# Two-layer graph network with attention and routed expert layers

A Trainium2 kernel in raw Bass, and a series of changes to it. Each change is traced through the code, then its result is given.

The kernel counts the edges of a 1250-node graph into an adjacency `AT` by one-hot matmuls, then runs a graph convolution, an eight-head attention, a mixture of experts, a gated SAGE stage and a last feed-forward part. Five engine programs (`sync`, Pool, `scalar`, `vector`, PE) run side by side and meet at named semaphores; `UnitPlan` turns phase and unit numbers into targets for `unit_ready`, `taken_by_vector` and `taken_by_scalar`. In the edge loop DVE fills eight one-hot slots, the PE accumulates packed counts in five PSUM banks, and ACT and DVE copy them to `cnt`, from which DVE splits two fields into `AT`. In the attention loop each iteration `b` handles a pair of heads in 20 steps: scores in banks 0 to 3, transposed probabilities in banks 4 to 6, and the weighted values in two 64-column halves of the first 128 columns of bank 7. Many buffers share SBUF bytes through explicit offsets, so waits also order the reuse of memory.

## The inputs

The reference program's inputs, by name, type and shape:

~~~text
x: float32 [1250, 512]
src: int32 [20000]
dst: int32 [20000]
L0_gnn_W1: float32 [512, 2048]
L0_gnn_b1: float32 [2048]
L0_gnn_W2: float32 [2048, 512]
L0_gnn_b2: float32 [512]
L0_ffn_ln1_g: float32 [512]
L0_ffn_ln1_b: float32 [512]
L0_ffn_Wq: float32 [512, 512]
L0_ffn_bq: float32 [512]
L0_ffn_Wk: float32 [512, 512]
L0_ffn_bk: float32 [512]
L0_ffn_Wv: float32 [512, 512]
L0_ffn_bv: float32 [512]
L0_ffn_Wo: float32 [512, 512]
L0_ffn_bo: float32 [512]
L0_ffn_gate_W: float32 [512, 8]
L0_ffn_gate_b: float32 [8]
L0_ffn_W1: float32 [8, 512, 2048]
L0_ffn_b1: float32 [8, 2048]
L0_ffn_W2: float32 [8, 2048, 512]
L0_ffn_b2: float32 [8, 512]
L1_gnn_gate_W: float32 [512, 4]
L1_gnn_gate_b: float32 [4]
L1_gnn_Wl: float32 [4, 2, 512, 512]
L1_gnn_bl: float32 [4, 2, 512]
L1_gnn_Wr: float32 [4, 2, 512, 512]
L1_ffn_gfc1_w: float32 [512, 512]
L1_ffn_gfc1_b: float32 [512]
L1_ffn_gfc2_w: float32 [8, 512]
L1_ffn_gfc2_b: float32 [8]
L1_ffn_W1: float32 [256, 512]
L1_ffn_b1: float32 [256]
L1_ffn_W2: float32 [512, 256]
L1_ffn_b2: float32 [512]
L1_ffn_ln_g: float32 [512]
L1_ffn_ln_b: float32 [512]
L1_ffn_tv_W1: float32 [8, 256, 512]
L1_ffn_tv_b1: float32 [8, 256]
L1_ffn_tv_W2: float32 [8, 512, 256]
L1_ffn_tv_b2: float32 [8, 512]
L1_ffn_tv_ln_g: float32 [8, 512]
L1_ffn_tv_ln_b: float32 [8, 512]
~~~

## The kernel

This version passes the check below. Parts that the changes do not touch are left out, as marked.

~~~python
from contextlib import ExitStack
import concourse.bass as bass
from concourse import mybir
F32 = mybir.dt.float32
F32R = mybir.dt.float32r
F16 = mybir.dt.float16
I32 = mybir.dt.int32
ALU = mybir.AluOpType
ACT = mybir.ActivationFunctionType
AX = mybir.AxisListType.X
N = 1250
NE = 20000
P = 125
NT = N // P
D = 512
KD = D // 128
FF = 2048
KF = FF // 128
HEADS, HD = 8, 64
EXPERTS = 8
SAGE = 4
MF = 256
KM = MF // 128
EPS = 1e-5
CHUNKS = [(0, 500), (500, 500), (1000, 250)]
TILES_OF = [range(0, 4), range(4, 8), range(8, 10)]
HALF = N // 2
FIELD = 4096.0
GROUP = 32
GROUPS = NE // P // GROUP
PACKED = HALF // P
DCH = 418
NDC = 3
NPAD = DCH * NDC
SLOTS = 8
class UnitPlan:
    def __init__(self, phases):
        self.at, units, v, a = {}, 0, 0, 0
        for name, owners, times in phases:
            self.at[name] = (units, v, a, owners)
            units += len(owners) * times
            v += owners.count("V") * times
            a += owners.count("A") * times
    def ready(self, name, k, i=0):
        units, _, _, owners = self.at[name]
        return i * len(owners) + (units + k + 1)
    def taken(self, name, k, i=0):
        _, v, a, owners = self.at[name]
        return (i * owners.count("V") + (v + owners[:k].count("V")),
                i * owners.count("A") + (a + owners[:k].count("A")))
    def size(self, name):
        return len(self.at[name][3])
def program(nc, t, out, spill, stop=None):
    U = UnitPlan([
        ("degree", "AAAA", 1),
        ("agg1", "V" * 12, 1),
        ("gcn", ("VA" * 8 + "VV") * 5, 1),
        ("agg2", "V" * NT, 1),
        ("xt1", "VA" * 5, 1),
# ... lines 60 to 78 left out
    with ctx:
        def sem(name):
            return ctx.enter_context(nc.semaphore(name))
        PS = ctx.enter_context(nc.psum_tensor("PS", [128, 8, 512], F32))
        BASE = 16512
        TOP = 229344
        def at(name, shape, dt, off):
            size = 2 if dt == F16 else 4
            for s in shape[1:]:
                size *= s
            assert BASE + off + size <= TOP, (name, BASE + off + size - TOP)
            return nc.alloc_sbuf_tensor_at(name, shape, dt, offset=BASE + off), off + (size + 31) // 32 * 32
# ... lines 91 to 98 left out
        rstd, o = at("rstd", [P, NT], F32, o)
        dcol, o = at("dcol", [P, NT], F32, o)
        l0b1, o = at("l0b1", [128, KF], F32, o)
        bq, o = at("bq", [128, KD], F32, o)
        bk, o = at("bk", [128, KD], F32, o)
        b1e, o = at("b1e", [128, EXPERTS, KF], F32, o)
        b1c, o = at("b1c", [128, KF], F32, o)
        gbc, o = at("gbc", [128, EXPERTS], F32, o)
        ga, o = at("ga", [P, NT, EXPERTS], F32, o)
        gc, o = at("gc", [P, NT, SAGE], F32, o)
        gb, o = at("gb", [P, NT, EXPERTS], F32, o)
        wexp, o = at("wexp", [P, NT, EXPERTS], F32, o)
        gs, o = at("gs", [P, 4, NT], F32, o)
# ... lines 112 to 118 left out
        XS, _ = at("XS", [P, NT, D], F32, 6144)
# ... lines 120 to 136 left out
        ZF, _ = at("ZF", [P, NT, D], F32, o2)
# ... lines 138 to 140 left out
        cnthi, _ = at("cnthi", [P, PACKED, DCH], I32, o2)
        cntlo, _ = at("cntlo", [P, PACKED, DCH], I32, o2 + 8384)
        zT, o5 = at("zT", [128, KF, 250], F32, o4)
        zsq, _ = at("zsq", [P, 2, D], F32, o4)
        znr, _ = at("znr", [P, NT, 8], F32, o4 + 4096)
        XNT, o = at("XNT", [128, KD, N], F32, A0)
        O, o = at("O", [P, NT, D], F32, A0)
        XN, o = at("XN", [P, NT, D], F32, o)
        qT, oq = at("qT", [128, KD, N], F32, o)
        OT, _ = at("OT", [128, KD, N], F32, o)
        kT, o = at("kT", [128, KD, N], F32, oq)
        V, o = at("V", [P, NT, D], F32, o)
        Wq, o = at("Wq", [128, KD, D], F32, o)
# ... lines 154 to 214 left out
        names = """unit_ready taken_by_vector taken_by_scalar vector_step scalar_step
            edges_in x_in w1_in w2_in l0b_in xback_in qkvw_in attnb_in wo_in gate_in moeb_in
            w1e_in0 w1e_in1 w2e_in0 w2e_in1 spilled unspilled gate2_in sl_in0 sl_in1 g1_in merge_in tv_in0 tv_in1 tv_in2 tv_in3
            out_stored iota_done ident_done adj_zero onehot_slots onehots_ready counts_by_scalar
            counts_by_vector fields_read adj_ready degree_root dinv_ready
            moments_ready std_ready norm_ready split_hi split_lo h2_hi znorm_sq znorm_sum znorm_root x_ready
            staged_by_vector staged_by_scalar scores_ready rowmax_ready exp_done pt_ready pt_by_vector pt_by_scalar
            pv_ready pv_taken gate_max gate_exp gates_ready wexpT_ready
            bias_added relu_done h1_ready relu2_done row3_ready ghm_ready gate_bc w_merged tail_ready
            const_ready tv_used resid_ready edges_staged bias_staged""".split()
        S = {n: sem(n) for n in names}
        def ready(eng, name, k, i=0):
            eng.wait_ge(S["unit_ready"], U.ready(name, k, i))
        def taken(eng, name, k, i=0):
            v, a = U.taken(name, k, i)
            eng.wait_ge(S["taken_by_vector"], v)
            eng.wait_ge(S["taken_by_scalar"], a)
        def bank(name, k):
            return PS[:, k % 8, :]
        SAGE_V = U.at["sage"][3].count("V")
        block = ctx.enter_context(nc.Block())
        def bcast(v, n=P):
            return v.rearrange("(a d) -> a d", a=1).to_broadcast([n, v.shape[0]])
        def tiles(v):
            return v.rearrange("(t p) d -> p t d", p=P)
        def rows(v):
            return v.rearrange("(k p) n -> p k n", p=128)
        @block.sync
        def _(sp):
# ... lines 244 to 248 left out
            sp.dma_start(bk[:], t["L0_ffn_bk"]).then_inc(S["l0b_in"], 16)
            sp.dma_start(b1e[:], t["L0_ffn_b1"]).then_inc(S["l0b_in"], 16)
            sp.wait_ge(S["adj_ready"], 1)
            sp.dma_start(W1[:], rows(t["L0_gnn_W1"])).then_inc(S["w1_in"], 16)
# ... lines 253 to 256 left out
            sp.dma_start(b2bc[:], bcast(t["L0_gnn_b2"])).then_inc(S["xback_in"], 16)
            sp.dma_start(spill, AT[:].bitcast(F32)).then_inc(S["spilled"], 16)
            ready(sp, "agg2", NT - 1)
            sp.wait_ge(S["x_ready"], NT)
# ... lines 261 to 268 left out
            sp.dma_start(gW[:], rows(t["L0_ffn_gate_W"])).then_inc(S["gate_in"], 16)
            sp.dma_start(gbias[:], bcast(t["L0_ffn_gate_b"])).then_inc(S["gate_in"], 16)
            sp.dma_start(b2e[:], t["L0_ffn_b2"]).then_inc(S["gate_in"], 16)
            with sp.Fori(0, EXPERTS // 2) as i:
                for s in range(2):
                    sp.wait_ge(S["unit_ready"], i * (2 * U.size("moe")) + (U.ready("moe", U.size("moe") - 1) - (2 - s) * U.size("moe")))
                    sp.wait_ge(S["spilled"], 16)
                    w1 = t["L0_ffn_W1"][bass.ds(i * 2 + s, 1)].rearrange("a (k p) n -> p (a k) n", p=128)
                    w2 = t["L0_ffn_W2"][bass.ds(i * 2 + s, 1)].rearrange("a (k p) n -> p (a k) n", p=128)
                    sp.dma_start(W1e[:, s], w1).then_inc(S[f"w1e_in{s}"], 16)
                    sp.dma_start(W2e[:, s], w2).then_inc(S[f"w2e_in{s}"], 16)
            ready(sp, "moe", U.size("moe") - 1, EXPERTS - 1)
            taken(sp, "xt2", 0)
            sp.dma_start(AT[:].bitcast(F32), spill).then_inc(S["unspilled"], 16)
            sp.dma_start(gW2[:], rows(t["L1_gnn_gate_W"])).then_inc(S["gate2_in"], 16)
            sp.dma_start(gbias2[:], bcast(t["L1_gnn_gate_b"])).then_inc(S["gate2_in"], 16)
            sp.wait_ge(S["gates_ready"], 2)
            with sp.Fori(0, SAGE) as i:
                for l in range(2):
                    if l == 0:
                        sp.wait_ge(S["taken_by_vector"], i * SAGE_V + (U.taken("sage", NT)[0] - SAGE_V))
                    else:
                        sp.wait_ge(S["taken_by_vector"], U.taken("sage", 0, i)[0])
                    sp.wait_ge(S["gates_ready"], 2)
                    wl = t["L1_gnn_Wl"][bass.ds(i, 1), l].rearrange("a (k p) n -> p (a k) n", p=128)
                    wr = t["L1_gnn_Wr"][bass.ds(i, 1), l].rearrange("a (k p) n -> p (a k) n", p=128)
                    sp.dma_start(Wsl[:, l], wl).then_inc(S[f"sl_in{l}"], 16)
                    sp.dma_start(Wsr[:, l], wr).then_inc(S[f"sl_in{l}"], 16)
                    sp.dma_start(blbc[:, l], t["L1_gnn_bl"][bass.ds(i, 1), l].to_broadcast([P, D])).then_inc(S[f"sl_in{l}"], 16)
            taken(sp, "xt3", 0)
            ready(sp, "sage", U.size("sage") - 1, SAGE - 1)
# ... lines 300 to 308 left out
            for n in range(2 * EXPERTS):
                e, second = n // 2, n % 2
                if n >= 4:
                    sp.wait_ge(S["tv_used"], n - 3)
                v = t["L1_ffn_tv_W2"][e] if second else t["L1_ffn_tv_W1"][e]
                k = KM if second else KD
# ... lines 315 to 321 left out
        def _(pool):
            pool.iota(iota[:], [[1, NPAD]], base=0, channel_multiplier=0, allow_small_or_imprecise_dtypes=True).then_inc(S["iota_done"], 1)
            pool.iota(idx8[:], [[-1, EXPERTS]], base=EXPERTS, channel_multiplier=0, allow_small_or_imprecise_dtypes=True).then_inc(S["iota_done"], 1)
            pool.memset(ident[:], 0.0).then_inc(S["ident_done"], 1)
            pool.memset(onesr[:].bitcast(F32), 1.0).then_inc(S["ident_done"], 1)
            pool.memset(eps[:], EPS).then_inc(S["ident_done"], 1)
            pool.wait_ge(S["ident_done"], 3)
            pool.affine_select(out=ident[:], in_=ident[:], compare_op=ALU.not_equal, fill=1.0, base=0,
                               pattern=[[-1, 128]], channel_multiplier=1).then_inc(S["ident_done"], 1)
            pool.memset(AT[:].bitcast(F32), 0.0).then_inc(S["adj_zero"], 1)
            pool.wait_ge(S["attnb_in"], 64)
            ready(pool, "xt1", NT - 1)
            for i in range(NT):
                pool.tensor_tensor(XN[:, i], XN[:, i], bobc[:], ALU.add).then_inc(S["resid_ready"], 1)
        def pt_out_scalar(act, b, i):
            act.wait_ge(S["pt_ready"], b * 60 + (3 * i + 2))
            act.wait_ge(S["pv_ready"], b * 20 + max(0, i - 1))
            act.activation(PT[:, i % 2, 4:8, :], PS[0:P, 4 + (3 * i + 1) % 3, 0:500].rearrange("p (k n) -> p k n", n=P),
                           ACT.Copy).then_inc(S["pt_by_scalar"], 1)
        @block.scalar
        def _(act):
            TV, TA = S["taken_by_vector"], S["taken_by_scalar"]
            def root(k):
                act.wait_ge(S["moments_ready"], NT * (k + 1))
                if k:
                    act.wait_ge(S["std_ready"], k)
                act.activation(std[:], mv[:, :, 1], ACT.Sqrt, bias=eps[0:P, :]).then_inc(S["std_ready"], 1)
            act.wait_ge(S["ident_done"], 4)
            root(0)
            with act.Fori(0, GROUPS) as g:
                for j in range(NDC):
                    act.wait_ge(S["onehot_slots"], g * (NDC * GROUP) + (SLOTS + (j + 1) * GROUP))
                    act.wait_ge(S["fields_read"], g * NDC + j)
                    for r in range(3):
                        ins = act.activation(cnt[:, r], PS[0:P, r, 0:DCH], ACT.Copy)
                    ins.then_inc(S["counts_by_scalar"], 1)
            for k in range(3):
                ready(act, "degree", k)
                act.activation(rowbc[:, k * DCH:(k + 1) * DCH], bank("degree", k)[:, 0:DCH], ACT.Sqrt).then_inc(TA, 1)
            ready(act, "degree", 3)
            act.activation(dcol[:], bank("degree", 3)[0:P, 0:2 * NT].rearrange("p (t a) -> p t a", a=2)[:, :, 0], ACT.Sqrt).then_inc(TA, 1)
            for i in range(NT):
                act.wait_ge(S["norm_ready"], i + 1)
                act.activation(XH[:, i], XS[:, i], ACT.Copy).then_inc(S["split_hi"], 1)
            act.wait_ge(S["l0b_in"], 64)
            for c in range(5):
                for f in range(1, KF, 2):
                    k = 18 * c + f
                    ready(act, "gcn", k)
                    act.activation(zT[:, f], bank("gcn", k)[:, 0:250], ACT.Relu, bias=l0b1[:, f:f + 1]).then_inc(TA, 1)
                for i in range(2):
                    k, tt = 18 * c + KF + i, 2 * c + i
                    ready(act, "gcn", k)
                    act.activation(XH[:, tt], bank("gcn", k)[0:P, :], ACT.Copy, scale=dcol[:, tt:tt + 1]).then_inc(S["h2_hi"], 1)
            for i in range(NT):
                taken(act, "agg2", i + 1)
# ... lines 378 to 383 left out
            def transposed(name, dst, stride=P):
                for i in range(1, NT, 2):
                    ready(act, name, i)
                    act.activation(dst[:, :, i * P:(i + 1) * P], bank(name, i)[:, 0:KD * P].rearrange("p (k n) -> p k n", k=KD),
                                   ACT.Copy).then_inc(TA, 1)
            transposed("xt1", XNT)
            for n in range(1, 24, 2):
# ... lines 391 to 393 left out
                if n < 12:
                    act.wait_ge(S["const_ready"], 1)
                    act.activation(qT[:, f, lo:lo + w], bank("qkv", n)[:, 0:w], ACT.Identity, bias=bq[:, f:f + 1], scale=-0.125).then_inc(TA, 1)
                else:
                    act.activation(kT[:, f, lo:lo + w], bank("qkv", n)[:, 0:w], ACT.Identity, bias=bk[:, f:f + 1]).then_inc(TA, 1)
            with act.Fori(0, HEADS // 2) as b:
                act.wait_ge(S["pv_ready"], b * 20)
                taken(act, "qkv", U.size("qkv"))
                for hh in range(2):
                    act.activation(ks[:, hh:hh + 1], kT[64 * hh:64 * hh + 64, bass.ds(b, 1)], ACT.Copy).then_inc(S["staged_by_scalar"], 1)
                for i in range(20):
                    act.wait_ge(S["rowmax_ready"], b * 20 + (i + 1))
                    act.wait_ge(S["pt_ready"], b * 60 + max(0, 3 * (i - 1)))
                    for k, (lo, w) in enumerate(CHUNKS):
                        act.activation(Pr[:, i % 2, lo:lo + w], PS[0:P, (3 * i + k) % 4, 0:w], ACT.Exp, bias=smb[:, i % 2:i % 2 + 1],
                                       scale=-1.0, accum_out=sms[:, i % 2, k:k + 1]).then_inc(S["exp_done"], 1)
                    if i:
                        pt_out_scalar(act, b, i - 1)
                pt_out_scalar(act, b, 19)
            transposed("ot", OT)
            root(2)
            transposed("ht", XNT)
            act.wait_ge(S["gate_max"], 1)
            act.activation(ga[:], ga[:], ACT.Exp).then_inc(S["gate_exp"], 1)
            with act.Fori(0, EXPERTS) as e:
                u = 0
                act.wait_ge(TA, U.taken("moe", 0, e)[1])
                act.wait_ge(S["gates_ready"], 1)
                act.activation(b1c[:], b1e[:, bass.ds(e, 1)].rearrange("p a k -> p (a k)"), ACT.Copy).then_inc(S["bias_staged"], 1)
                act.wait_ge(S["bias_staged"], e + 1)
                for c, (lo, w) in enumerate(CHUNKS):
                    for f in range(KF):
                        ready(act, "moe", u, e)
                        act.activation(hid[:, f, 0:w], bank("moe", u)[:, 0:w], ACT.Gelu_apprx_tanh, bias=b1c[:, f:f + 1]).then_inc(TA, 1)
                        u += 1
                    u += len(TILES_OF[c])
            root(3)
            transposed("xt2", XNT3)
            for i in range(NT):
                act.wait_ge(S["norm_ready"], 3 * NT + i + 1)
                act.activation(HH[:, i], XN3[:, i], ACT.Copy).then_inc(S["split_hi"], 1)
            act.wait_ge(S["gate_max"], 2)
            act.activation(ga[:, :, 0:SAGE], ga[:, :, 0:SAGE], ACT.Exp).then_inc(S["gate_exp"], 1)
            with act.Fori(0, SAGE) as e:
                for i in range(NT):
                    act.wait_ge(S["bias_added"], e * (2 * NT) + (i + 1))
                    act.activation(HH[:, i], bank("sage", i)[0:P, :], ACT.Relu).then_inc(S["relu_done"], 1)
                for c in range(5):
                    for i in range(2):
                        k = NT + 8 * c + 4 + i
                        ready(act, "sage", k, e)
                        act.activation(hTc[:, :, i, :], bank("sage", k)[:, 0:KD * 126].rearrange("p (k n) -> p k n", k=KD), ACT.Copy).then_inc(TA, 1)
                    for i in range(2):
                        k, tt = NT + 8 * c + 6 + i, 2 * c + i
                        act.wait_ge(S["bias_added"], e * (2 * NT) + (NT + tt + 1))
                        act.activation(bank("sage", k)[0:P, :], bank("sage", k)[0:P, :], ACT.Relu).then_inc(S["relu2_done"], 1)
            root(4)
            transposed("xt3", XNT4)
            act.wait_ge(S["g1_in"], 32)
            for n in range(12):
# ... lines 454 to 456 left out
                act.activation(bank("gh", n)[:, 0:w], bank("gh", n)[:, 0:w], ACT.Relu, bias=g1b[:, f:f + 1],
                               accum_out=ghs[:, f, c:c + 1]).then_inc(TA, 1)
            act.wait_ge(S["w_merged"], 1)
            for n in range(6):
                f, c = n // 3, n % 3
                lo, w = CHUNKS[c]
                ready(act, "up", n)
                act.activation(upT[:, f, lo:lo + w], bank("up", n)[:, 0:w], ACT.Relu, bias=m1b[:, f:f + 1]).then_inc(TA, 1)
            root(5)
        @block.vector
        def _(dve):
            TV, TA = S["taken_by_vector"], S["taken_by_scalar"]
            steps = [0]
            def did(ins):
                ins.then_inc(S["vector_step"], 1)
                steps[0] += 1
                return steps[0]
            def own(n, extra=0):
                dve.wait_ge(S["vector_step"], extra + n)
            def moments(i, src):
                own(did(dve.bn_stats(bnst[:, i], src)))
                dve.bn_aggr(mv[:, i], bnst[:, i]).then_inc(S["moments_ready"], 1)
            def inverse(k):
                dve.wait_ge(S["std_ready"], k + 1)
                own(did(dve.reciprocal(rstd[:], std[:])))
            def normalized(i, dst, src):
                return dve.tensor_scalar(dst, src, mv[:, i, 0:1], rstd[:, i:i + 1], ALU.subtract, ALU.mult)
# ... lines 484 to 492 left out
            dve.wait_ge(S["iota_done"], 2)
            dve.wait_ge(S["adj_zero"], 1)
            dve.memset(ohs[:], 0.0).then_inc(S["onehot_slots"], SLOTS)
            def field(n, j, part):
                cols = slice(j * DCH, (j + 1) * DCH)
                if part == 0:
                    dve.wait_ge(S["counts_by_scalar"], n)
                    dve.wait_ge(S["counts_by_vector"], n)
                    dve.tensor_scalar(cnthi[:], cnt[:], 12, None, ALU.arith_shift_right)
                elif part == 1:
                    dve.tensor_scalar(cntlo[:], cnt[:], 4095, None, ALU.bitwise_and).then_inc(S["fields_read"], 1)
                elif part == 2:
                    dve.wait_ge(S["fields_read"], n)
                    dve.tensor_tensor(AT[:, PACKED:NT, cols], AT[:, PACKED:NT, cols].bitcast(F32), cnthi[:], ALU.add)
                else:
                    dve.tensor_tensor(AT[:, 0:PACKED, cols], AT[:, 0:PACKED, cols].bitcast(F32), cntlo[:], ALU.add)
            def counts(n):
                dve.wait_ge(S["onehot_slots"], n * GROUP + SLOTS)
                for r in range(3, PACKED):
                    ins = dve.tensor_copy(cnt[:, r], PS[0:P, r, 0:DCH])
                ins.then_inc(S["counts_by_vector"], 1)
            def onehots(g, first):
                cols = bass.ds(g * GROUP, GROUP)
                if not first:
                    dve.wait_ge(S["onehots_ready"], g * (NDC * GROUP))
                for m, v in enumerate((srcf, srcw, dstf)):
                    ins = dve.tensor_copy(edge[:, m], v[:, cols])
                ins.then_inc(S["edges_staged"], 1)
                dve.wait_ge(S["edges_staged"], g + 1)
                for j in range(NDC):
                    n = g * NDC + j
                    for c in range(GROUP):
                        dve.wait_ge(S["onehot_slots"], g * (NDC * GROUP) + (j * GROUP + c + 1))
                        dve.tensor_scalar(ohs[:, c % SLOTS], iota[:, 0:HALF], edge[:, 0, c:c + 1], edge[:, 1, c:c + 1], ALU.is_equal, ALU.mult)
                        dve.tensor_scalar(ohd[:, c % SLOTS], iota[:, j * DCH:(j + 1) * DCH], edge[:, 2, c:c + 1], None, ALU.is_equal).then_inc(S["onehots_ready"], 1)
                        if first and j == 0:
                            continue
                        if c == SLOTS - 1:
                            counts(n)
                        if c in (8, 12, 16, 20):
                            field(n, (j - 1) % NDC, (c - 8) // 4)
# ... lines 534 to 555 left out
            for k in range(12):
                c, f = k // KD, k % KD
                lo, w = CHUNKS[c]
                ready(dve, "agg1", k)
                dve.tensor_tensor(aggT[:, f, lo:lo + w], bank("agg1", k)[:, 0:w], rowbc[:, lo:lo + w], ALU.mult).then_inc(TV, 1)
            dve.wait_ge(S["l0b_in"], 64)
            dve.tensor_scalar(bq[:], bq[:], -0.125, None, ALU.mult).then_inc(S["const_ready"], 1)
            for c in range(5):
                for f in range(0, KF, 2):
                    k = 18 * c + f
                    ready(dve, "gcn", k)
                    dve.tensor_scalar(zT[:, f], bank("gcn", k)[:, 0:250], l0b1[:, f:f + 1], 0.0, ALU.add, ALU.max).then_inc(TV, 1)
                for i in range(2):
                    k, tt = 18 * c + KF + i, 2 * c + i
# ... lines 570 to 573 left out
            def groupsum(i):
                dve.wait_ge(S["znorm_sq"], i + 1)
                dve.tensor_reduce(znr[:, i], zsq[:, i % 2].rearrange("p (g d) -> p g d", g=8), AX, ALU.add).then_inc(S["znorm_sum"], 1)
# ... lines 577 to 599 left out
            def transposed(name, dst):
                for i in range(0, NT, 2):
                    ready(dve, name, i)
                    dve.tensor_copy(dst[:, :, i * P:(i + 1) * P], bank(name, i)[:, 0:KD * P].rearrange("p (k n) -> p k n", k=KD)).then_inc(TV, 1)
            transposed("xt1", XNT)
            dve.wait_ge(S["const_ready"], 1)
            for n in range(0, 24, 2):
                f, c = (n % 12) // 3, n % 3
                lo, w = CHUNKS[c]
                ready(dve, "qkv", n)
                if n < 12:
                    dve.tensor_scalar(qT[:, f, lo:lo + w], bank("qkv", n)[:, 0:w], -0.125, bq[:, f:f + 1], ALU.mult, ALU.add).then_inc(TV, 1)
                else:
                    dve.tensor_scalar(kT[:, f, lo:lo + w], bank("qkv", n)[:, 0:w], bk[:, f:f + 1], None, ALU.add).then_inc(TV, 1)
            dve.wait_ge(S["attnb_in"], 64)
            for i in range(NT):
                ready(dve, "qkv", 24 + i)
                dve.tensor_tensor(V[:, i], bank("qkv", 24 + i)[0:P, :], bvbc[:], ALU.add).then_inc(TV, 1)
            per = 60
            with dve.Fori(0, HEADS // 2) as b:
                base = steps[0]
                taken(dve, "qkv", U.size("qkv"))
                for hh in range(2):
                    dve.tensor_copy(qs[:, hh:hh + 1], qT[64 * hh:64 * hh + 64, bass.ds(b, 1)]).then_inc(S["staged_by_vector"], 1)
                def rowmax(i):
                    for k, (lo, w) in enumerate(CHUNKS):
                        dve.wait_ge(S["scores_ready"], b * 60 + (3 * i + k + 1))
                        ins = dve.tensor_reduce(smm[:, i % 2, k:k + 1], PS[0:P, (3 * i + k) % 4, 0:w], AX, ALU.min)
                    own(did(ins), b * per)
                    dve.scalar_tensor_tensor(out=smb[:, i % 2:i % 2 + 1], in0=smm[:, i % 2, 0:1], scalar=smm[:, i % 2, 1:2],
                                             in1=smm[:, i % 2, 2:3], op0=ALU.min, op1=ALU.min).then_inc(S["rowmax_ready"], 1)
                def weighted(i):
                    hh, tt = i // NT, i % NT
                    dve.wait_ge(S["pv_ready"], b * 20 + (i + 1))
                    dve.tensor_scalar(O[:, tt, bass.ds(b * 128 + hh * 64, 64)], PS[0:P, 7, 64 * (i % 2):64 * (i % 2) + 64],
                                      smr[:, i % 2:i % 2 + 1], None, ALU.mult).then_inc(S["pv_taken"], 1)
                rowmax(0)
                for i in range(20):
                    if i < 19:
                        rowmax(i + 1)
                    for k in (0, 2):
                        nb = 4 if k == 0 else 2
                        dve.wait_ge(S["pt_ready"], b * 60 + (3 * i + k + 1))
                        dve.wait_ge(S["pv_ready"], b * 20 + max(0, i - 1))
                        dve.tensor_copy(PT[:, i % 2, 4 * k:4 * k + nb, :], PS[0:P, 4 + (3 * i + k) % 3, 0:nb * P].rearrange("p (k n) -> p k n", n=P)).then_inc(S["pt_by_vector"], 1)
                    if i:
                        weighted(i - 1)
                    dve.wait_ge(S["exp_done"], b * 60 + 3 * i + 3)
                    own(did(dve.scalar_tensor_tensor(out=smr[:, 2 + i % 2:3 + i % 2], in0=sms[:, i % 2, 0:1], scalar=sms[:, i % 2, 1:2],
                                                     in1=sms[:, i % 2, 2:3], op0=ALU.add, op1=ALU.add)), b * per)
# ... lines 650 to 653 left out
            transposed("ot", OT)
            dve.wait_ge(S["resid_ready"], NT)
            for i in range(NT):
                ready(dve, "wo", i)
# ... lines 658 to 670 left out
            def over_experts(v, n):
                return v.rearrange("p (t a) -> p t a", a=1).to_broadcast([P, NT, n])
            def first_hot(hot, src, top, n):
                own(did(dve.tensor_reduce(top, src, AX, ALU.max)))
                own(did(dve.tensor_tensor(hot, src, over_experts(top, n), ALU.is_equal)))
                order = idx8[:, 0:n].rearrange("p (a e) -> p a e", a=1).to_broadcast([P, NT, n])
                own(did(dve.tensor_tensor(hot, hot, order, ALU.mult)))
                own(did(dve.tensor_reduce(gs[:, 3], hot, AX, ALU.max)))
                own(did(dve.tensor_tensor(hot, hot, over_experts(gs[:, 3], n), ALU.is_equal)))
            def probabilities(name, bias, n, time):
                g = ga[:, :, 0:n]
                ready(dve, name, 0)
                dve.tensor_tensor(g, bank(name, 0)[0:P, 0:NT * n].rearrange("p (t e) -> p t e", e=n),
                                  bias[:].rearrange("p (a e) -> p a e", a=1).to_broadcast([P, NT, n]), ALU.add).then_inc(TV, 1)
                dve.wait_ge(TV, U.taken(name, 1)[0])
                own(did(dve.tensor_reduce(gs[:, 0], g, AX, ALU.max)))
                dve.tensor_tensor(g, g, over_experts(gs[:, 0], n), ALU.subtract).then_inc(S["gate_max"], 1)
                dve.wait_ge(S["gate_exp"], time)
                own(did(dve.tensor_reduce(gs[:, 1], g, AX, ALU.add)))
                own(did(dve.reciprocal(gs[:, 2], gs[:, 1])))
                own(did(dve.tensor_tensor(g, g, over_experts(gs[:, 2], n), ALU.mult)))
# ... lines 692 to 751 left out
                def low_part(i):
                    dve.wait_ge(S["relu_done"], e * NT + (i + 1))
                    dve.scalar_tensor_tensor(out=HL[:, i], in0=bank("sage", i)[0:P, :], scalar=0.0,
                                             in1=HH[:, i].bitcast(F32), op0=ALU.max, op1=ALU.subtract).then_inc(TV, 1)
# ... lines 756 to 833 left out
        def _(pe):
            UR = S["unit_ready"]
            def free(name, k, i=0):
                if k == 0:
                    taken(pe, name, 0, i)
                elif k >= 8:
                    taken(pe, name, k - 7, i)
            def product(dst, lhs, rhs):
                for n, (a, b) in enumerate(zip(lhs, rhs)):
                    ins = pe.matmul(dst, a, b, start=(n == 0), stop=(n == len(lhs) - 1))
                return ins
            def transposes(name, src, wait, base):
                for i in range(NT):
                    pe.wait_ge(S[wait], base + i + 1)
                    free(name, i)
                    for k in range(KD):
                        ins = pe.transpose(bank(name, i)[:, k * P:(k + 1) * P], src[:, i, k * 128:(k + 1) * 128], ident[0:P, 0:P])
                    ins.then_inc(UR, 1)
            def blocks(m, lo, w):
                return [m[:, k, lo:lo + w] for k in range(m.shape[1])]
            with pe.Fori(0, GROUPS) as g:
                for j in range(NDC):
                    pe.wait_ge(S["counts_by_scalar"], g * NDC + j)
                    for c in range(GROUP):
                        pe.wait_ge(S["onehots_ready"], g * (NDC * GROUP) + (j * GROUP + c + 1))
                        for r in range(PACKED):
                            if c == 0 and r == 3:
                                pe.wait_ge(S["counts_by_vector"], g * NDC + j)
                            ins = pe.matmul(PS[0:P, r, 0:DCH], ohs[:, c % SLOTS, r * P:(r + 1) * P], ohd[:, c % SLOTS],
                                            start=(c == 0), stop=(c == GROUP - 1))
                        ins.then_inc(S["onehot_slots"], 1)
            pe.wait_ge(S["adj_ready"], 1)
            for k in range(3):
                product(bank("degree", k)[:, 0:DCH], [onesr[0:P, :]] * NT, [AT[:, s, k * DCH:(k + 1) * DCH] for s in range(NT)]).then_inc(UR, 1)
            for i in range(NT):
                ins = product(bank("degree", 3)[0:P, 2 * i:2 * i + 2], [AT[:, s, i * P:(i + 1) * P] for s in range(NT)], [onesr[0:P, 0:2]] * NT)
            ins.then_inc(UR, 1)
            def aggregate(name, k0, hi, lo_, c, cols, i=0):
                lo, w = cols
                for f in range(KD):
                    free(name, k0 + f, i)
                    lhs = [h[:, s, f * 128:(f + 1) * 128] for h in (hi, lo_) for s in range(NT)]
                    rhs = [AT[:, s, lo:lo + w] for _ in range(2) for s in range(NT)]
                    product(bank(name, k0 + f)[:, 0:w], lhs, rhs).then_inc(UR, 1)
# ... lines 878 to 900 left out
            for n in range(24):
                f, c = (n % 12) // 3, n % 3
                free("qkv", n)
                product(bank("qkv", n)[:, 0:CHUNKS[c][1]], blocks((Wq, Wk)[n // 12], f * 128, 128), blocks(XNT, *CHUNKS[c])).then_inc(UR, 1)
            for i in range(NT):
                free("qkv", 24 + i)
                product(bank("qkv", 24 + i)[0:P, :], blocks(XNT, i * P, P), blocks(Wv, 0, D)).then_inc(UR, 1)
            taken(pe, "qkv", U.size("qkv"))
            with pe.Fori(0, HEADS // 2) as b:
                pe.wait_ge(S["exp_done"], b * 60)
                pe.wait_ge(S["pv_taken"], b * 20)
                pe.wait_ge(S["pt_by_scalar"], b * 20)
                def scores(i):
                    hh, tt = i // NT, i % NT
                    pe.wait_ge(S["staged_by_vector"], b * 2 + (hh + 1))
                    pe.wait_ge(S["staged_by_scalar"], b * 2 + (hh + 1))
                    for k, (lo, w) in enumerate(CHUNKS):
                        n = 3 * i + k
                        if n >= 4:
                            pe.wait_ge(S["exp_done"], b * 60 + (n - 3))
                        pe.matmul(PS[0:P, n % 4, 0:w], qs[:, hh, tt * P:(tt + 1) * P], ks[:, hh, lo:lo + w], start=True, stop=True).then_inc(S["scores_ready"], 1)
                def transpose_p(i):
                    for k, (lo, w) in enumerate(CHUNKS):
                        pe.wait_ge(S["exp_done"], b * 60 + (3 * i + k + 1))
                        if i:
                            if k == 1:
                                pe.wait_ge(S["pt_by_scalar"], b * 20 + i)
                            else:
                                pe.wait_ge(S["pt_by_vector"], b * 40 + (2 * i - (1 if k == 0 else 0)))
                        for m in range(w // P):
                            ins = pe.transpose(PS[0:P, 4 + (3 * i + k) % 3, m * P:(m + 1) * P], Pr[:, i % 2, lo + m * P:lo + (m + 1) * P], ident[0:P, 0:P])
                        ins.then_inc(S["pt_ready"], 1)
                def values(i):
                    hh = i // NT
                    pe.wait_ge(S["pt_by_vector"], b * 40 + 2 * (i + 1))
                    pe.wait_ge(S["pt_by_scalar"], b * 20 + (i + 1))
                    pe.wait_ge(S["pv_taken"], b * 20 + i)
                    for s in range(NT):
                        ins = pe.matmul(PS[0:P, 7, 64 * (i % 2):64 * (i % 2) + 64], PT[:, i % 2, s, :], V[:, s, bass.ds(b * 128 + hh * 64, 64)],
                                        start=(s == 0), stop=(s == NT - 1))
                    ins.then_inc(S["pv_ready"], 1)
                scores(0)
                for i in range(20):
# ... lines 944 to 948 left out
                values(19)
            pe.wait_ge(S["pv_taken"], HEADS * NT)
            pe.wait_ge(S["pt_by_scalar"], HEADS * NT)
            transposes("ot", O, "pv_taken", HEADS * NT - NT)
            taken(pe, "ot", NT)
# ... lines 954 to 962 left out
            ins.then_inc(UR, 1)
            pe.wait_ge(S["gates_ready"], 1)
            for c, r in enumerate(TILES_OF):
                for m, tt in enumerate(r):
# ... lines 967 to 974 left out
                    def e_free(k):
                        v, a = U.taken("moe", max(0, k - 7), 0)
                        nv, na = U.at["moe"][3].count("V"), U.at["moe"][3].count("A")
                        if k == 0 or k >= 8:
                            pe.wait_ge(S["taken_by_vector"], e2 * (2 * nv) + (v + s * nv))
                            pe.wait_ge(S["taken_by_scalar"], e2 * (2 * na) + (a + s * na))
# ... lines 981 to 1058 left out
_IN = ["x", "src", "dst", "L0_gnn_W1", "L0_gnn_b1", "L0_gnn_W2", "L0_gnn_b2", "L0_ffn_ln1_g", "L0_ffn_ln1_b",
# ... lines 1060 to 1064 left out
def _laid_out(inputs):
    import numpy as np
    a = {k: np.asarray(inputs[k]) for k in _IN}
    for k in ("L0_gnn_b1", "L0_ffn_bq", "L0_ffn_bk", "L1_ffn_gfc1_b", "L1_ffn_b1"):
        a[k] = a[k].reshape(-1, 128).T
    a["L0_ffn_b1"] = a["L0_ffn_b1"].reshape(EXPERTS, KF, 128).transpose(2, 0, 1)
    a["L1_ffn_tv_b1"] = a["L1_ffn_tv_b1"].reshape(EXPERTS, KM, 128).transpose(2, 1, 0)
    for k in ("L1_ffn_gfc1_w", "L1_ffn_gfc2_w", "L1_ffn_W1", "L1_ffn_W2"):
        a[k] = a[k].T
    for k in ("L1_ffn_tv_W1", "L1_ffn_tv_W2"):
        a[k] = a[k].transpose(0, 2, 1)
    return {k: np.ascontiguousarray(v) for k, v in a.items()}
def build(arrays):
    import concourse.bacc as bacc
    nc = bacc.Bacc("TRN2", target_bir_lowering=False, num_devices=1)
    t = {k: nc.dram_tensor(f"in_{k}", v.shape, mybir.dt.from_np(v.dtype), kind="ExternalInput").ap() for k, v in arrays.items()}
    out = nc.dram_tensor("out_0", (N, D), F32, kind="ExternalOutput").ap()
    spill = nc.dram_tensor("adjacency_spill", (P, NT, NPAD), F32, kind="Internal").ap()
    program(nc, t, out, spill)
    return nc
def kernel(**inputs):
    from concourse.bass_utils import run_bass_kernel_spmd
    arrays = _laid_out(inputs)
    nc = build(arrays)
    r = run_bass_kernel_spmd(nc, [{f"in_{k}": v for k, v in arrays.items()}], core_ids=[0])
    return r.results[0]["out_0"]
~~~

## The check

Each version is built for the chip and then run in the instruction-level simulator with its race detector on. The run must end, and the outputs must be finite and agree with the reference within bounds. A version can fail by a data race (a PSUM bank conflict among them), a semaphore race, a deadlock, NaN or inf, wrong values, a read of memory that it has not written, or a refusal by the build. The simulator fills memory that was never written with NaN and refuses most reads of bytes that still belong to an earlier tile.

## Change 1, to the kernel above

This one passes the check and is taken as given; a later change starts from it.

~~~diff
--- before.py
+++ after.py
@@ -329,13 +329,18 @@
             pool.affine_select(out=ident[:], in_=ident[:], compare_op=ALU.not_equal, fill=1.0, base=0,
                                pattern=[[-1, 128]], channel_multiplier=1).then_inc(S["ident_done"], 1)
             pool.memset(AT[:].bitcast(F32), 0.0).then_inc(S["adj_zero"], 1)
+            pool.wait_ge(S["adj_zero"], 1)
+            pool.memset(cnt[:, 0:3], 0).then_inc(S["counts_by_scalar"], 1)
+            pool.memset(cnt[:, 3:PACKED], 0).then_inc(S["counts_by_vector"], 1)
+            pool.memset(cntlo[:], 0).then_inc(S["fields_read"], 1)
             pool.wait_ge(S["attnb_in"], 64)
             ready(pool, "xt1", NT - 1)
             for i in range(NT):
                 pool.tensor_tensor(XN[:, i], XN[:, i], bobc[:], ALU.add).then_inc(S["resid_ready"], 1)
         def pt_out_scalar(act, b, i):
             act.wait_ge(S["pt_ready"], b * 60 + (3 * i + 2))
-            act.wait_ge(S["pv_ready"], b * 20 + max(0, i - 1))
+            if i >= 2:
+                act.wait_ge(S["pv_ready"], b * 20 + (i - 1))
             act.activation(PT[:, i % 2, 4:8, :], PS[0:P, 4 + (3 * i + 1) % 3, 0:500].rearrange("p (k n) -> p k n", n=P),
                            ACT.Copy).then_inc(S["pt_by_scalar"], 1)
         @block.scalar
@@ -351,7 +356,7 @@
             with act.Fori(0, GROUPS) as g:
                 for j in range(NDC):
                     act.wait_ge(S["onehot_slots"], g * (NDC * GROUP) + (SLOTS + (j + 1) * GROUP))
-                    act.wait_ge(S["fields_read"], g * NDC + j)
+                    act.wait_ge(S["fields_read"], g * NDC + (j + 1))
                     for r in range(3):
                         ins = act.activation(cnt[:, r], PS[0:P, r, 0:DCH], ACT.Copy)
                     ins.then_inc(S["counts_by_scalar"], 1)
@@ -397,13 +402,13 @@
                 else:
                     act.activation(kT[:, f, lo:lo + w], bank("qkv", n)[:, 0:w], ACT.Identity, bias=bk[:, f:f + 1]).then_inc(TA, 1)
             with act.Fori(0, HEADS // 2) as b:
-                act.wait_ge(S["pv_ready"], b * 20)
                 taken(act, "qkv", U.size("qkv"))
                 for hh in range(2):
                     act.activation(ks[:, hh:hh + 1], kT[64 * hh:64 * hh + 64, bass.ds(b, 1)], ACT.Copy).then_inc(S["staged_by_scalar"], 1)
                 for i in range(20):
                     act.wait_ge(S["rowmax_ready"], b * 20 + (i + 1))
-                    act.wait_ge(S["pt_ready"], b * 60 + max(0, 3 * (i - 1)))
+                    if i >= 2:
+                        act.wait_ge(S["pt_ready"], b * 60 + 3 * (i - 1))
                     for k, (lo, w) in enumerate(CHUNKS):
                         act.activation(Pr[:, i % 2, lo:lo + w], PS[0:P, (3 * i + k) % 4, 0:w], ACT.Exp, bias=smb[:, i % 2:i % 2 + 1],
                                        scale=-1.0, accum_out=sms[:, i % 2, k:k + 1]).then_inc(S["exp_done"], 1)
@@ -496,13 +501,13 @@
             def field(n, j, part):
                 cols = slice(j * DCH, (j + 1) * DCH)
                 if part == 0:
-                    dve.wait_ge(S["counts_by_scalar"], n)
-                    dve.wait_ge(S["counts_by_vector"], n)
+                    dve.wait_ge(S["counts_by_scalar"], n + 1)
+                    dve.wait_ge(S["counts_by_vector"], n + 1)
                     dve.tensor_scalar(cnthi[:], cnt[:], 12, None, ALU.arith_shift_right)
                 elif part == 1:
                     dve.tensor_scalar(cntlo[:], cnt[:], 4095, None, ALU.bitwise_and).then_inc(S["fields_read"], 1)
                 elif part == 2:
-                    dve.wait_ge(S["fields_read"], n)
+                    dve.wait_ge(S["fields_read"], n + 1)
                     dve.tensor_tensor(AT[:, PACKED:NT, cols], AT[:, PACKED:NT, cols].bitcast(F32), cnthi[:], ALU.add)
                 else:
                     dve.tensor_tensor(AT[:, 0:PACKED, cols], AT[:, 0:PACKED, cols].bitcast(F32), cntlo[:], ALU.add)
@@ -640,7 +645,8 @@
                     for k in (0, 2):
                         nb = 4 if k == 0 else 2
                         dve.wait_ge(S["pt_ready"], b * 60 + (3 * i + k + 1))
-                        dve.wait_ge(S["pv_ready"], b * 20 + max(0, i - 1))
+                        if i >= 2:
+                            dve.wait_ge(S["pv_ready"], b * 20 + (i - 1))
                         dve.tensor_copy(PT[:, i % 2, 4 * k:4 * k + nb, :], PS[0:P, 4 + (3 * i + k) % 3, 0:nb * P].rearrange("p (k n) -> p k n", n=P)).then_inc(S["pt_by_vector"], 1)
                     if i:
                         weighted(i - 1)
@@ -853,12 +859,12 @@
                 return [m[:, k, lo:lo + w] for k in range(m.shape[1])]
             with pe.Fori(0, GROUPS) as g:
                 for j in range(NDC):
-                    pe.wait_ge(S["counts_by_scalar"], g * NDC + j)
+                    pe.wait_ge(S["counts_by_scalar"], g * NDC + (j + 1))
                     for c in range(GROUP):
                         pe.wait_ge(S["onehots_ready"], g * (NDC * GROUP) + (j * GROUP + c + 1))
                         for r in range(PACKED):
                             if c == 0 and r == 3:
-                                pe.wait_ge(S["counts_by_vector"], g * NDC + j)
+                                pe.wait_ge(S["counts_by_vector"], g * NDC + (j + 1))
                             ins = pe.matmul(PS[0:P, r, 0:DCH], ohs[:, c % SLOTS, r * P:(r + 1) * P], ohd[:, c % SLOTS],
                                             start=(c == 0), stop=(c == GROUP - 1))
                         ins.then_inc(S["onehot_slots"], 1)
@@ -907,9 +913,6 @@
                 product(bank("qkv", 24 + i)[0:P, :], blocks(XNT, i * P, P), blocks(Wv, 0, D)).then_inc(UR, 1)
             taken(pe, "qkv", U.size("qkv"))
             with pe.Fori(0, HEADS // 2) as b:
-                pe.wait_ge(S["exp_done"], b * 60)
-                pe.wait_ge(S["pv_taken"], b * 20)
-                pe.wait_ge(S["pt_by_scalar"], b * 20)
                 def scores(i):
                     hh, tt = i // NT, i % NT
                     pe.wait_ge(S["staged_by_vector"], b * 2 + (hh + 1))
@@ -934,7 +937,8 @@
                     hh = i // NT
                     pe.wait_ge(S["pt_by_vector"], b * 40 + 2 * (i + 1))
                     pe.wait_ge(S["pt_by_scalar"], b * 20 + (i + 1))
-                    pe.wait_ge(S["pv_taken"], b * 20 + i)
+                    if i:
+                        pe.wait_ge(S["pv_taken"], b * 20 + i)
                     for s in range(NT):
                         ins = pe.matmul(PS[0:P, 7, 64 * (i % 2):64 * (i % 2) + 64], PT[:, i % 2, s, :], V[:, s, bass.ds(b * 128 + hh * 64, 64)],
                                         start=(s == 0), stop=(s == NT - 1))
~~~

## Change 2, to the kernel above

This one passes the check and is taken as given; some later changes start from it.

~~~diff
--- before.py
+++ after.py
@@ -102,7 +102,6 @@
         bq, o = at("bq", [128, KD], F32, o)
         bk, o = at("bk", [128, KD], F32, o)
         b1e, o = at("b1e", [128, EXPERTS, KF], F32, o)
-        b1c, o = at("b1c", [128, KF], F32, o)
         gbc, o = at("gbc", [128, EXPERTS], F32, o)
         ga, o = at("ga", [P, NT, EXPERTS], F32, o)
         gc, o = at("gc", [P, NT, SAGE], F32, o)
@@ -221,7 +220,7 @@
             staged_by_vector staged_by_scalar scores_ready rowmax_ready exp_done pt_ready pt_by_vector pt_by_scalar
             pv_ready pv_taken gate_max gate_exp gates_ready wexpT_ready
             bias_added relu_done h1_ready relu2_done row3_ready ghm_ready gate_bc w_merged tail_ready
-            const_ready tv_used resid_ready edges_staged bias_staged""".split()
+            const_ready tv_used resid_ready edges_staged""".split()
         S = {n: sem(n) for n in names}
         def ready(eng, name, k, i=0):
             eng.wait_ge(S["unit_ready"], U.ready(name, k, i))
@@ -272,7 +271,6 @@
             with sp.Fori(0, EXPERTS // 2) as i:
                 for s in range(2):
                     sp.wait_ge(S["unit_ready"], i * (2 * U.size("moe")) + (U.ready("moe", U.size("moe") - 1) - (2 - s) * U.size("moe")))
-                    sp.wait_ge(S["spilled"], 16)
                     w1 = t["L0_ffn_W1"][bass.ds(i * 2 + s, 1)].rearrange("a (k p) n -> p (a k) n", p=128)
                     w2 = t["L0_ffn_W2"][bass.ds(i * 2 + s, 1)].rearrange("a (k p) n -> p (a k) n", p=128)
                     sp.dma_start(W1e[:, s], w1).then_inc(S[f"w1e_in{s}"], 16)
@@ -286,10 +284,11 @@
             with sp.Fori(0, SAGE) as i:
                 for l in range(2):
                     if l == 0:
+                        sp.wait_ge(S["unit_ready"], i * U.size("sage") + (U.ready("sage", NT - 1) - U.size("sage")))
                         sp.wait_ge(S["taken_by_vector"], i * SAGE_V + (U.taken("sage", NT)[0] - SAGE_V))
                     else:
+                        sp.wait_ge(S["unit_ready"], i * U.size("sage") + (U.ready("sage", 0) - 1))
                         sp.wait_ge(S["taken_by_vector"], U.taken("sage", 0, i)[0])
-                    sp.wait_ge(S["gates_ready"], 2)
                     wl = t["L1_gnn_Wl"][bass.ds(i, 1), l].rearrange("a (k p) n -> p (a k) n", p=128)
                     wr = t["L1_gnn_Wr"][bass.ds(i, 1), l].rearrange("a (k p) n -> p (a k) n", p=128)
                     sp.dma_start(Wsl[:, l], wl).then_inc(S[f"sl_in{l}"], 16)
@@ -397,8 +396,8 @@
                 else:
                     act.activation(kT[:, f, lo:lo + w], bank("qkv", n)[:, 0:w], ACT.Identity, bias=bk[:, f:f + 1]).then_inc(TA, 1)
             with act.Fori(0, HEADS // 2) as b:
+                taken(act, "qkv", U.size("qkv"))
                 act.wait_ge(S["pv_ready"], b * 20)
-                taken(act, "qkv", U.size("qkv"))
                 for hh in range(2):
                     act.activation(ks[:, hh:hh + 1], kT[64 * hh:64 * hh + 64, bass.ds(b, 1)], ACT.Copy).then_inc(S["staged_by_scalar"], 1)
                 for i in range(20):
@@ -417,14 +416,11 @@
             act.activation(ga[:], ga[:], ACT.Exp).then_inc(S["gate_exp"], 1)
             with act.Fori(0, EXPERTS) as e:
                 u = 0
-                act.wait_ge(TA, U.taken("moe", 0, e)[1])
-                act.wait_ge(S["gates_ready"], 1)
-                act.activation(b1c[:], b1e[:, bass.ds(e, 1)].rearrange("p a k -> p (a k)"), ACT.Copy).then_inc(S["bias_staged"], 1)
-                act.wait_ge(S["bias_staged"], e + 1)
                 for c, (lo, w) in enumerate(CHUNKS):
                     for f in range(KF):
                         ready(act, "moe", u, e)
-                        act.activation(hid[:, f, 0:w], bank("moe", u)[:, 0:w], ACT.Gelu_apprx_tanh, bias=b1c[:, f:f + 1]).then_inc(TA, 1)
+                        act.activation(hid[:, f, 0:w], bank("moe", u)[:, 0:w], ACT.Gelu_apprx_tanh,
+                                       bias=b1e[:, bass.ds(e, 1), f:f + 1].rearrange("p a b -> p (a b)")).then_inc(TA, 1)
                         u += 1
                     u += len(TILES_OF[c])
             root(3)
~~~

## Change 3, on top of change 2

~~~diff
--- before.py
+++ after.py
@@ -143,7 +143,7 @@
         zsq, _ = at("zsq", [P, 2, D], F32, o4)
         znr, _ = at("znr", [P, NT, 8], F32, o4 + 4096)
         XNT, o = at("XNT", [128, KD, N], F32, A0)
-        O, o = at("O", [P, NT, D], F32, A0)
+        O, _ = at("O", [P, NT, D], F32, A0)
         XN, o = at("XN", [P, NT, D], F32, o)
         qT, oq = at("qT", [128, KD, N], F32, o)
         OT, _ = at("OT", [128, KD, N], F32, o)
@@ -425,11 +425,11 @@
                     u += len(TILES_OF[c])
             root(3)
             transposed("xt2", XNT3)
+            act.wait_ge(S["gate_max"], 2)
+            act.activation(ga[:, :, 0:SAGE], ga[:, :, 0:SAGE], ACT.Exp).then_inc(S["gate_exp"], 1)
             for i in range(NT):
                 act.wait_ge(S["norm_ready"], 3 * NT + i + 1)
                 act.activation(HH[:, i], XN3[:, i], ACT.Copy).then_inc(S["split_hi"], 1)
-            act.wait_ge(S["gate_max"], 2)
-            act.activation(ga[:, :, 0:SAGE], ga[:, :, 0:SAGE], ACT.Exp).then_inc(S["gate_exp"], 1)
             with act.Fori(0, SAGE) as e:
                 for i in range(NT):
                     act.wait_ge(S["bias_added"], e * (2 * NT) + (i + 1))
~~~

The change stops the allocation of `O` from advancing `o`, so `XN` is placed from the end of `XNT`, and moves the second gate `Exp` ahead of the `HH` copies. Two things are to be checked: whether `gate_max` can reach 2 without those copies, and whether the bytes of `O` and of the buffers placed after `XNT` stay disjoint while both are live.

The second `gate_max` increment comes from DVE's `probabilities`, which is defined, and so called, after the attention loop. On ACT the moved wait also stands after that loop, behind `root(3)`. Its order against the `HH` copies turns on DVE lines that are not printed, and the attention loop is met first.

`XNT` takes 4 * 1250 * 4 = 20000 bytes from `A0`, a multiple of 32, so `XN` now starts at `A0` + 20000. `O` takes 10 * 512 * 4 = 20480 bytes from `A0`. The last 480 bytes of `O`, columns 392 to 511 of tile 9, are columns 0 to 119 of `XN[:, 0]`.

Pool adds `bobc` into `XN[:, 0]` after `xt1` and raises `resid_ready`. DVE runs `dve.wait_ge(S["resid_ready"], NT)` only after the loop and `transposed("ot", OT)`. At `b` = 3, `weighted(9)` writes columns 384 to 447 of tile 9, of which those from 392 on lie in the overlap. The loop's waits, such as `pv_ready`, `pt_ready` and `exp_done`, count PE and ACT work. DVE's write to `O` and Pool's write to `XN` are unordered on shared bytes: a data race.

Verdict: it fails with a data race.

Result: the version failed with a data race.

~~~text
RaceCondition: Single-core race (core 0)
WRITE(O_98) without proper synchronization with prior op WRITE(XN_99) which is Pool instruction #13, but this WRITE is only synchronized with Pool instructions through #12.
Prior Instruction I-363 :  PL TensorTensor wait:S[unit_ready]>=126 out=[dt.float32@XN_99_set:[[5120, 125], [1, 512]]] in=[dt.float32@XN_99_set:[[5120, 125], [1, 512]], dt.float32@bobc_112_set:[[512, 125], [1, 512]]] op=AluOpType.add  update:S[resid_ready]++1
[cut]
~~~

## Change 4, to the kernel above

~~~diff
--- before.py
+++ after.py
@@ -907,9 +907,6 @@
                 product(bank("qkv", 24 + i)[0:P, :], blocks(XNT, i * P, P), blocks(Wv, 0, D)).then_inc(UR, 1)
             taken(pe, "qkv", U.size("qkv"))
             with pe.Fori(0, HEADS // 2) as b:
-                pe.wait_ge(S["exp_done"], b * 60)
-                pe.wait_ge(S["pv_taken"], b * 20)
-                pe.wait_ge(S["pt_by_scalar"], b * 20)
                 def scores(i):
                     hh, tt = i // NT, i % NT
                     pe.wait_ge(S["staged_by_vector"], b * 2 + (hh + 1))
@@ -934,7 +931,8 @@
                     hh = i // NT
                     pe.wait_ge(S["pt_by_vector"], b * 40 + 2 * (i + 1))
                     pe.wait_ge(S["pt_by_scalar"], b * 20 + (i + 1))
-                    pe.wait_ge(S["pv_taken"], b * 20 + i)
+                    if i:
+                        pe.wait_ge(S["pv_taken"], b * 20 + i)
                     for s in range(NT):
                         ins = pe.matmul(PS[0:P, 7, 64 * (i % 2):64 * (i % 2) + 64], PT[:, i % 2, s, :], V[:, s, bass.ds(b * 128 + hh * 64, 64)],
                                         start=(s == 0), stop=(s == NT - 1))
~~~

The change removes the three PE waits at the head of the attention loop and makes the `pv_taken` wait in `values` conditional on a nonzero `i`. Two things are to be checked: whether bank 7 has been read by the previous iteration's last `weighted` before `values(0)` writes it, and whether banks 0 to 6 have been read before the next iteration's `scores` and `transpose_p` overwrite them.

The targets `b * 20 + i` count twenty `pv_taken` per iteration, so the last read of bank 7 in an iteration is its twentieth `weighted`. `values(0)` still runs `pe.wait_ge(S["pt_by_vector"], b * 40 + 2 * (i + 1))`, here `b * 40 + 2`. Earlier iterations give only `b * 40`, so DVE has finished both step-0 copies of the new iteration. VectorE's queue is strict FIFO, which puts the old `weighted` before them, and bank 7 has been read.

Banks 0 to 3 hold scores 56 to 59 at the end of an iteration. `transpose_p(19)` waits for `exp_done` at `b * 60 + 60`, and the `Exp` of that step waited for `rowmax_ready` at `b * 20 + 20`, so both readers are done. Banks 4 to 6 are read by the copies that `values(19)` awaits: `pt_by_vector` at `b * 40 + 40`, `pt_by_scalar` at `b * 20 + 20`. The next `scores(0)` and `transpose_p(0)` follow `values(19)` in the PE's program, so every bank has been read before it is written.

Verdict: it passes the check.

Result: the version passed the check.

## Change 5, on top of change 4

~~~diff
--- before.py
+++ after.py
@@ -640,7 +640,8 @@
                     for k in (0, 2):
                         nb = 4 if k == 0 else 2
                         dve.wait_ge(S["pt_ready"], b * 60 + (3 * i + k + 1))
-                        dve.wait_ge(S["pv_ready"], b * 20 + max(0, i - 1))
+                        if i >= 2:
+                            dve.wait_ge(S["pv_ready"], b * 20 + (i - 1))
                         dve.tensor_copy(PT[:, i % 2, 4 * k:4 * k + nb, :], PS[0:P, 4 + (3 * i + k) % 3, 0:nb * P].rearrange("p (k n) -> p k n", n=P)).then_inc(S["pt_by_vector"], 1)
                     if i:
                         weighted(i - 1)
@@ -853,7 +854,7 @@
                 return [m[:, k, lo:lo + w] for k in range(m.shape[1])]
             with pe.Fori(0, GROUPS) as g:
                 for j in range(NDC):
-                    pe.wait_ge(S["counts_by_scalar"], g * NDC + j)
+                    pe.wait_ge(S["counts_by_scalar"], g * NDC + (j + 1))
                     for c in range(GROUP):
                         pe.wait_ge(S["onehots_ready"], g * (NDC * GROUP) + (j * GROUP + c + 1))
                         for r in range(PACKED):
~~~

The change skips the vector engine's `pv_ready` wait for the `PT` copies of the first two steps of each head pair and raises the PE's `counts_by_scalar` wait by one. Two things are to be checked: whether `PT` has been read by the previous iteration's `values` before those copies overwrite it, and whether `counts_by_scalar` can reach each value the PE awaits without matmuls that come after the wait.

For `i` of 0 or 1, DVE's copies into `PT` still wait for `pt_ready` at `b * 60 + (3 * i + k + 1)`, a count that needs a transpose of the present iteration. The PE issues it after the previous `values(19)`, the last reader of `PT`, and matmuls complete in program order (the Trainium skill, TensorE: Matmul & The Clock Gate). Both halves of `PT` have been read.

`counts_by_scalar` starts at 0, and ACT raises it once per chunk after its three copies from PSUM. At `g` = 0, `j` = 0 the PE now waits for 0 * 3 + 1 = 1 ahead of its first matmul. ACT's first copy waits for `onehot_slots` at 8 + 32 = 40. DVE's memset of `ohs` gives 8 of these; the other 32 come from the matmuls of this same chunk, all behind the PE's wait.

DVE fills eight slots, and for `c` = 8 it waits for `onehot_slots` at 9, which also needs a matmul. The PE waits for ACT, while ACT and DVE wait for the PE. The counts stay at 0 and 8: a deadlock.

Verdict: it deadlocks.

Result: the version deadlocked.

~~~text
DeadlockException: Deadlock detected!
simulate(): machine quiescent with 17 timeline(s) still parked — deadlock:
  core 0 I-10781: parked on SemWait { wait: SyncWait { sync_type: semaphore, id: 137, ant_name: Some("counts_by_scalar"), wait_mode: sem_ge_reg, wait_value: None, wait_reg: Some("PE_tmp_4515") }, receive_overhead_ns: 12 }
  core 0 I-1463: parked on SemWait { wait: SyncWait { sync_type: semaphore, id: 135, ant_name: Some("onehot_slots"), wait_mode: sem_ge_imm, wait_value: Some(9), wait_reg: None }, receive_overhead_ns: 7 }
  core 0 I-1464: parked on DeviceAcquire { device: Engine { engine: DVE, component: WAIT_STAGE }, role: OTHER, parts: DeviceParts { mask: 65535, mode: 0 } }
  core 0 I-1466: parked on DeviceAcquire { device: Engine { engine: DVE, component: WAIT_STAGE }, role: OTHER, parts: DeviceParts { mask: 65535, mode: 0 } }
[cut]
~~~

## Change 6, on top of change 1

~~~diff
--- before.py
+++ after.py
@@ -407,8 +407,7 @@
                     act.activation(ks[:, hh:hh + 1], kT[64 * hh:64 * hh + 64, bass.ds(b, 1)], ACT.Copy).then_inc(S["staged_by_scalar"], 1)
                 for i in range(20):
                     act.wait_ge(S["rowmax_ready"], b * 20 + (i + 1))
-                    if i >= 2:
-                        act.wait_ge(S["pt_ready"], b * 60 + 3 * (i - 1))
+                    act.wait_ge(S["pt_ready"], b * 60 + max(0, 3 * (i - 1)))
                     for k, (lo, w) in enumerate(CHUNKS):
                         act.activation(Pr[:, i % 2, lo:lo + w], PS[0:P, (3 * i + k) % 4, 0:w], ACT.Exp, bias=smb[:, i % 2:i % 2 + 1],
                                        scale=-1.0, accum_out=sms[:, i % 2, k:k + 1]).then_inc(S["exp_done"], 1)
~~~

The change makes ACT's `pt_ready` wait before the `Exp` writes to `Pr` unconditional, with a target of `b * 60` for the first two steps. Two things are to be checked: whether `pt_ready` can reach `b * 60` without ACT work that follows the wait, and whether each half of `Pr` has been transposed by the PE before `Exp` overwrites it.

`transpose_p` raises `pt_ready` three times in each of twenty steps, so `b * 60` is the total of the earlier iterations. Just ahead of the wait ACT passes `rowmax_ready` at `b * 20 + (i + 1)`. DVE gives that after `scores(0)` of this iteration, which the PE issues behind the previous `values(19)`. That call waited for all forty `pt_by_vector` of its iteration, the last of which waited for the sixtieth `pt_ready`. So the target is already reached. What the scores need from ACT is earlier work: `staged_by_scalar` before the step loop, and for step 1 the `exp_done` of step 0.

`Exp` at step `i` overwrites `Pr[:, i % 2]`, filled two steps before. For `i` of 2 or more, `b * 60 + 3 * (i - 1)` counts three transposed chunks for each of steps 0 to `i - 2`. For `i` of 0 and 1 the halves hold steps 18 and 19 of the previous iteration, and `b * 60` covers both. Each increment sits on the last transpose of its chunk, and the PE completes in program order, so the reads are finished.

Verdict: it passes the check.

Result: the version passed the check.

## Change 7, on top of change 2

~~~diff
--- before.py
+++ after.py
@@ -930,7 +930,7 @@
                     hh = i // NT
                     pe.wait_ge(S["pt_by_vector"], b * 40 + 2 * (i + 1))
                     pe.wait_ge(S["pt_by_scalar"], b * 20 + (i + 1))
-                    pe.wait_ge(S["pv_taken"], b * 20 + i)
+                    pe.wait_ge(S["pv_taken"], b * 20 + max(0, i - 1))
                     for s in range(NT):
                         ins = pe.matmul(PS[0:P, 7, 64 * (i % 2):64 * (i % 2) + 64], PT[:, i % 2, s, :], V[:, s, bass.ds(b * 128 + hh * 64, 64)],
                                         start=(s == 0), stop=(s == NT - 1))
~~~

The change lowers the `pv_taken` target in `values` from `b * 20 + i` to `b * 20 + max(0, i - 1)`. Two things are to be checked: whether the half of bank 7 that `values(i)` overwrites has already been read by `weighted(i - 2)`, and whether the PE's writes to bank 7 remain ordered against the vector engine's read of the other half in `weighted(i - 1)`.

`values(i)` writes 64 columns of bank 7 at `64 * (i % 2)`, the half that `weighted(i - 2)` read. `pv_taken` rises once per `weighted`, so the target `b * 20 + (i - 1)` counts `weighted(0)` to `weighted(i - 2)`, and `b * 20` counts all of the earlier iterations. The half being overwritten has been read.

Take `i` = 1. `values(1)` waits for `pt_by_vector` at `b * 40 + 4`, `pt_by_scalar` at `b * 20 + 2` and `pv_taken` at `b * 20`. In DVE's step 1 the two `PT` copies that complete the first count stand before `weighted(0)`, and `rowmax(2)`, which ACT's copy needs, stands before them. All three waits can pass with `weighted(0)` still to run. `weighted(0)` itself waits for `pv_ready` at `b * 20 + 1`, given by `values(0)`.

The PE can thus write columns 64 to 127 of bank 7 while DVE reads columns 0 to 63, both on partitions 0 to 124. The Trainium skill, PSUM, states that two engines on one bank and quadrant collide even on disjoint columns, with wrong data read: a race.

Verdict: it fails with a data race.

Result: the version failed with a data race.

~~~text
PsumBankConflict: PSUM bank conflict (core 0): DVE READ(PS) and the earlier PE WRITE(PS) both use PSUM bank 7, partitions 0-31, and nothing orders them: the earlier instruction is PE instruction #3679 and engine DVE is only synchronized with PE instructions through #3665. Two engines may not access one 2048-byte PSUM bank within the same 32-partition quadrant at the same time, reads included and whether or not their bytes overlap (here partitions 0-124 on PE and 0-124 on DVE): the bank is one single-ported RAM per partition and the hardware does not arbitrate. On trn2 the NEFF runs to completion and NRT reports TRAINIUM_NC_ERROR_TYPE_PSUM_COLLISION (NRT_EXEC_COMPLETED_WITH_ERR, code 1004), a colliding read can return corrupted data and a colliding Activation or DVE write is mostly dropped; measured for every pairing of a PE write, an Activation read or write and a DVE read or write in one block, clean across quadrants and across banks. Order the two with a semaphore wait, or put them on different banks. (neuron-cc's scheduler fences such pairs, in a pass concourse does not run; Tile serializes the accesses to each PSUM bank.)
[cut]
~~~
